# A change to a kernel

A Trainium2 kernel in raw Bass for eight cores. Each change is traced through the code before it is run; then its result is given, and at the end why.

## The inputs

From the reference program:

~~~python
kernel_name = 'mk_seq_postln_d2_jaxref_r8_812db2'
~~~

The reference program's inputs, by name, type and shape, before any split over the cores:

~~~text
L0_attn_x: float32 [4, 512, 512]
L0_attn_wq: float32 [512, 4096]
L0_attn_wk: float32 [512, 1024]
L0_attn_wv: float32 [512, 1024]
L0_attn_wo: float32 [4096, 512]
L0_ffn_w12: float32 [1024, 512]
L0_ffn_b12: float32 [1024]
L0_ffn_w3: float32 [512, 512]
L0_ffn_b3: float32 [512]
L1_attn_w_attn: float32 [512, 1536]
L1_attn_b_attn: float32 [1536]
L1_attn_w_proj: float32 [512, 512]
L1_attn_b_proj: float32 [512]
L1_ffn_w12: float32 [1024, 512]
L1_ffn_b12: float32 [1024]
L1_ffn_w3: float32 [512, 512]
L1_ffn_b3: float32 [512]
~~~

## The kernel

This version passes the check below. Parts that the changes do not touch are left out, as marked.

~~~python
import numpy as np
import concourse.bass as bass
from concourse import mybir
from contextlib import ExitStack
P = 128
CORES = 8
BATCH, SEQ, HID = 4, 512, 512
SHARE = CORES // BATCH
TT = SEQ // P
HC = HID // P
GROUPS, QH, HD = 8, 4, 128
L0_SCALE = float(HD) ** -0.5
# ... lines 13 to 24 left out
LOADS = [("kv0", "kv0", 1024), ("q0", "q0", 2048), ("kv1", "kv1", 1024), ("q1", "q1", 2048), ("o0", "o0", 2048)]
for _g in range(2, GROUPS):
    LOADS += [(f"kv{_g}", f"kv{_g % 2}", 1024), (f"q{_g}", f"q{_g % 2}", 2048),
              (f"o{_g - 1}", f"o{(_g - 1) % 2}", 2048)]
LOADS += [("up0a", "q0", 2048), ("o7", "o1", 2048), ("up0b", "q1", 2048), ("down0", "o0", 2048),
          ("key1", "kv", 2048), ("value1", "o1", 2048), ("query1", "q0", 2048), ("up1a", "q1", 2048),
          ("proj1", "o0", 2048), ("up1b", "o1", 2048), ("down1", "kv", 2048)]
SLOPES = ((2.0 ** (-2.0 ** (-(np.log2(H1) - 3)))) ** np.arange(1, H1 + 1, dtype=np.float32)).astype(np.float32)
LOAD_NO = {name: m for m, (name, _, _) in enumerate(LOADS)}
EARLY = 2
FIRST_FILL, LN_FILL, SCORES_FILL, SOFTMAX_FILL = 20, 24, 12, 12
QUERY_FILL = 10
Q0_STAGE = ((0, 512), (1, 512), (0, 0), (1, 0))
SLOT = {name: slot for name, slot, _ in LOADS}
def build(nc, x, xT, weights, b12, b12_rows, battn, bias_rows, rope, mask0, rel, ident, headscale, out):
    f32, f32r, i32 = mybir.dt.float32, mybir.dt.float32r, mybir.dt.int32
    ALU, ACT = mybir.AluOpType, mybir.ActivationFunctionType
    ctx = ExitStack()
    with ctx:
        def sb(name, shape, dt=f32):
            return ctx.enter_context(nc.sbuf_tensor(name, shape, dt))
        def sem(name):
            return ctx.enter_context(nc.semaphore(name))
        stage = sb("stage", [P, 2, 1024])
        w_h = {s: sb(f"w{s}_h", [P, HC * 512], f32r) for s in ("q0", "q1", "o0", "o1", "kv")}
        w_l = {s: sb(f"w{s}_l", [P, HC * 512], f32r) for s in ("q0", "q1", "o0", "o1", "kv")}
        xn = sb("xn", [P, TT, HID])
        xT_h = sb("xT_h", [P, HC, SEQ], f32r)
        xT_l = sb("xT_l", [P, HC, SEQ], f32r)
        k_hl = sb("k_hl", [P, 2, 2, SEQ], f32r)
        q_hl = sb("q_hl", [P, 2, 2, SEQ], f32r)
        v_hl = sb("v_hl", [P, 2, 2, TT, P], f32r)
        with nc.sbuf_tensor("pT_hl", [P, 2, 2, 7 * P], f32r) as pT_hl:
            pass
        v_pad = sb("v_pad", [P, TT, HID // PR * 3 * D1])
        v_pad_rest = sb("v_pad_rest", [P, 2 * 2 * 7 * P - TT * HID // PR * 3 * D1])
        ring = sb("ring", [P, 4, 512])
        aT_h = sb("aT_h", [P, 4, SEQ], f32r)
        aT_l = sb("aT_l", [P, 4, SEQ], f32r)
        probs_all = sb("probs", [P, 2048])
        work = sb("work", [P, 5, 512])
        tables = sb("tables", [P, 3 * SEQ])
        rel_t = sb("rel_t", [P, ROW])
        ident_t = sb("ident_t", [P, P])
        zeros_t = sb("zeros_t", [P, P])
        headscale_t = sb("headscale_t", [P, CH, 2])
        bias_t = sb("bias_t", [P, HID])
        b12_t = sb("b12_t", [P, 8])
        hb12_t = sb("hb12_t", [P, 8])
        battn_t = sb("battn_t", [P, 8])
        negmax = sb("negmax", [P, 8])
        negmax1 = sb("negmax1", [P, 12])
        sums = sb("sums", [P, 8])
        recips = sb("recips", [P, 8])
        sums1 = sb("sums1", [P, 2, H1])
        recips1 = sb("recips1", [P, 2, H1])
        stats = sb("stats", [P, 2, 6])
        meanvar = sb("meanvar", [P, 2, 2])
        newton = sb("newton", [P, 3, 2])
        k_h, k_l = k_hl[:, 0], k_hl[:, 1]
        q_h, q_l = q_hl[:, 0], q_hl[:, 1]
        pT_h, pT_l = pT_hl[:, 0], pT_hl[:, 1]
        x_raw = probs_all[:, :].rearrange("p (c s) -> p c s", c=HC)
        probs = probs_all[:, 0:1024].rearrange("p (a i k) -> p a i k", a=2, k=P)
        pT_raw = ring[:, :, :].rearrange("p a k -> p (a k)").rearrange("p (a j d k) -> p a j d k", a=2, d=2, k=P)
        cos_t, sin_t = tables[:, 0:SEQ], tables[:, SEQ:2 * SEQ]
        masks_t = tables[:, 2 * SEQ:2 * SEQ + 3 * P]
        older_t, same_T, older_T = (masks_t[:, a:a + P] for a in (0, P, 2 * P))
        bv_row, q_raw = tables[:, 0:HID], tuple(tables[:, a:a + OWN] for a in (HID, HID + OWN))
        recip_rows = tables[:, HID + 2 * OWN:HID + 3 * OWN].rearrange("p (i h d) -> p i h d", i=2, d=D1)
        work_all = work[:, :, :].rearrange("p a k -> p (a k)")
        probs_ring = [probs_all[:, 512 * a:512 * a + 512] for a in range(4)] + [ring[:, a, :] for a in (0, 1)]
        pT_ring = [work[:, a, :] for a in range(4)] + [ring[:, a, :] for a in (2, 3)]
        recipT, out1T = work[:, 4, 0:OWN], work[:, 4, OWN:2 * OWN]
        brows = stage[:, 0, :].rearrange("p (s f) -> p s f", s=2)
        gates = probs_all[:, :].rearrange("p (i s f) -> p i s f", i=2, s=2)
        tanhs = work_all[:, 0:2 * HID].rearrange("p (i s f) -> p i s f", i=2, s=2)
        k1_h, k1_l = (b[:, :, :, :].rearrange("p l b k -> p (l b) k") for b in (k_hl, q_hl))
        q1_h = v_hl[:, :, :, :, :].rearrange("p l b (e t) d -> p (l b) e (t d)", e=2)
        q1_l = (aT_h, aT_l)
        bank = [ctx.enter_context(nc.psum_tensor(f"bank{i}", [P, 512], f32)) for i in range(8)]
        A, S, T, O = bank[0:2], bank[2:4], bank[4:6], bank[6:8]
# ... lines 107 to 112 stand in the diff
        s_const = sem("constants_loaded")
        s_rel = sem("distances_loaded")
        s_hb = sem("halved_bias_ready")
        s_x = sem("x_loaded")
        s_xraw = [sem(f"x_transposed_loaded{c}") for c in range(HC)]
        s_x0_h = sem("x_transposed_high_done")
        s_x0 = sem("x_transposed_ready")
        s_stage = [sem(f"stage_full{i}") for i in range(2)]
        s_high = sem("weights_high_done")
        s_high0 = sem("first_weights_high_done")
        s_q0raw = [sem(f"first_query_weights_loaded{h}") for h in range(QH)]
        s_q0 = sem("first_head_query_weights_split")
        s_split = [sem(f"weights_split{i}") for i in range(2)]
        s_bias = sem("bias_row_loaded")
        s_bv = sem("value_bias_row_loaded")
        s_biased = sem("residual_biased")
        s_store = sem("out_stored")
        s_ln = sem("layernorm_done")
        s_tr = sem("xT_bank_full")
        s_tr_h = sem("xT_high_done")
        s_xT = sem("xT_ready")
        s_a = [sem(f"proj_bank_full{i}") for i in range(2)]
        s_a_free = [sem(f"proj_bank_free{i}") for i in range(2)]
        s_s = [sem(f"score_bank_full{i}") for i in range(2)]
        s_kv0 = sem("first_key_or_value_bank_full")
        s_k_free = sem("first_key_bank_free")
        s_t = [sem(f"transpose_bank_full{i}") for i in range(2)]
        s_o = [sem(f"out_bank_full{i}") for i in range(2)]
        s_o_free = [sem(f"out_bank_free{i}") for i in range(2)]
        s_swap = [sem(f"swapped{i}") for i in range(2)]
        s_swap_free = [sem(f"swapped_free{i}") for i in range(2)]
        s_rot = sem("rotated")
        s_rot_h = sem("rotated_high_done")
        s_k = sem("k_ready")
        s_q = sem("q_ready")
        s_vT = sem("vT_copied")
        s_v_h = sem("v_high_done")
        s_v = sem("v_ready")
        s_merged = sem("score_triangles_merged")
        s_masked = sem("scores_masked")
        s_exp = sem("exp_done")
        s_recip = sem("reciprocals_ready")
        s_p = sem("probs_ready")
        s_pT_raw = sem("pT_masked")
        s_pT_h = sem("pT_high_done")
        s_pT = sem("pT_ready")
        s_aT_h = sem("aT_high_done")
        s_aT = sem("aT_ready")
        s_wo_last = sem("last_out_bank_full")
        s_whole = sem("last_out_added")
        s_up = sem("ffn_up_bank_full")
        s_tanh = sem("ffn_tanh_done")
        s_g = sem("gated_done")
        s_g_h = sem("gated_high_done")
        s_gT = sem("gated_ready")
        s_down = sem("ffn_down_bank_full")
        s_added = sem("ffn_down_added")
        s1_own = sem("own_tokens_gathered")
        s1_vproj = sem("l1_value_bank_full")
        s1_v = sem("l1_values_ready")
        s1_kproj = sem("l1_key_bank_full")
        s1_kh = sem("l1_k_high_done")
        s1_k = sem("l1_k_ready")
        s1_qproj = sem("l1_query_bank_full")
        s1_qraw = sem("l1_q_copied")
        s1_qh = sem("l1_q_high_done")
        s1_q = sem("l1_q_ready")
        s1_s = sem("l1_scores_full")
        s1_zero = sem("l1_value_gaps_zeroed")
        s1_masked = sem("l1_scores_masked")
        s1_exp = sem("l1_exp_done")
        s1_t = sem("l1_transposes_full")
        s1_pT = [sem(f"l1_pT_copied{i}") for i in range(2)]
        s1_pv = sem("l1_quad_pv_done")
        s1_recip = sem("l1_reciprocals_ready")
        s1_rows = sem("l1_reciprocal_rows_ready")
        s1_rowsT = sem("l1_reciprocal_bank_full")
        s1_recipT = sem("l1_reciprocals_transposed")
        s1_out = sem("l1_out_normalised")
        s1_aT_h = sem("l1_aT_high_done")
# ... lines 193 to 215 left out
        FFNS = ((1, 0, (0, 1)), (2, 256, (2, 3)))
        V_BANK = (0, 1, 6, 7)
        K_BANK, Q_BANK1 = (bank[2], bank[3], bank[0], bank[1]), (T[0], T[1], O[0], O[1])
        PROJ_BANK = (O[0], bank[0])
        XT_BANK, UP_BANK, GT_BANK, DOWN_BANK = ((bank[3], O[0]), T), bank[1:3], ((bank[3], bank[0]), T), O
        def after(eng, s, count):
            if count > 0:
                eng.wait_ge(s, count)
        def word(ap):
            return ap.bitcast(f32)
        def slot_of(name):
            slot = SLOT[name]
            return ("kv", 1024 if slot == "kv1" else 0) if slot.startswith("kv") else (slot, 0)
        def split_parts(name, i):
            key, off = slot_of(name)
            half = LOADS[LOAD_NO[name]][2] // 2
            return key, slice(off + i * half, off + (i + 1) * half), stage[:, i, 0:half]
        def stage_no(name, i):
            return LOAD_NO[name] - (LOAD_NO[name] > LOAD_NO["q0"])
        def q0_parts(h):
            i, at = Q0_STAGE[h]
            return slice(h * HC * P, (h + 1) * HC * P), stage[:, i, at:at + HC * P]
        def bank_uses(b, n):
            if n == 0:
                return 0
            return 3 * n - 1 if b else max(2, 3 * n - 2)
        def q_at(n, h):
            if n == 0:
                return ((1, 0), (0, 0), (1, 1), (0, 1))[h]
            return ((1, 0), (1, 1), (0, 2 - (n == 1)), (1, 2))[h]
        def q_done(n, h):
            b, use = q_at(n, h)
            return bank_uses(b, n) + use + 1
        def v_done(n):
            return bank_uses(0, n) + 1 + (n > 1)
        T_USE = (0, 2, 3, 4)
        def t_at(n, h):
            u = 5 * n + (1 if h is None else T_USE[h])
            return u % 2, u // 2
        def slope(H):
            return float(SLOPES[H])
        UNITS = 3 * H1 // 2
        QUADS, DUOS = UNITS // 4, UNITS // 2
        RING = 6
        def heads_of(u):
            quad, r = divmod(u, 4)
            c, kind = divmod(quad, 3)
            H = c * HPC + 2 * r
            if kind == 0:
                return [(H + e, 0, slice(e * XK, (e + 1) * XK)) for e in range(2)]
            return [(H + kind - 1, 1, slice(0, YK))]
        def outs_of(c):
            return (slice(0, OWN),) if c < CH - 1 else (slice(0, P), slice(P, OWN))
        def quad_of(c, i):
            return 3 * c + (2 if c < CH - 1 or i == 1 else 0)
        def out_no(c, i):
            return c + i
        block = ctx.enter_context(nc.Block())
        @block.sync
        def _(sp):
            def load_half(name, i):
                m = LOAD_NO[name]
                cols = LOADS[m][2] // 2
                after(sp, s_split[i], m)
                sp.dma_start(stage[:, i, 0:cols], weights[name][:, i * cols:(i + 1) * cols]).then_inc(s_stage[i], 16)
            def load(name):
                for i in range(2):
                    load_half(name, i)
            def load_bias(k, used):
                after(sp, s_biased, used)
                sp.dma_start(bias_t[:, :], bias_rows[k]).then_inc(s_bias, 16)
            def load_x(c):
                sp.dma_start(x_raw[:, c, :], xT[:, c, :]).then_inc(s_xraw[c], 16)
            def load_q0(h):
                _, raw = q0_parts(h)
                sp.dma_start(raw, weights["q0"][:, h * HC * P:(h + 1) * HC * P]).then_inc(s_q0raw[h], 16)
            load_half("kv0", 0)
            for c in range(HC):
                load_x(c)
            load_q0(0)
# ... lines 296 to 305 stand in the diff
            load("kv1")
            sp.dma_start(ident_t[:, :], ident).then_inc(s_ident, 16)
            load("q1")
            sp.dma_start(xn[:, :, :], x).then_inc(s_x, 16)
            for dst, src in ((headscale_t[:, :, :], headscale), (battn_t[:, :], battn), (b12_t[:, :], b12)):
                sp.dma_start(dst, src).then_inc(s_const, 16)
            sp.dma_start(rel_t[:, :], rel).then_inc(s_rel, 16)
            load_bias(0, 0)
            for name, _, _ in LOADS[4:LOAD_NO["value1"] + 1]:
                load(name)
            sp.wait_ge(s_masked, 8 * GROUPS)
            sp.dma_start(bv_row, bias_rows[3]).then_inc(s_bv, 16)
            load_bias(1, 4)
            load("query1")
            load("up1a")
            load("proj1")
            load_bias(2, 6)
            load("up1b")
            load("down1")
            sp.wait_ge(s_split[0], len(LOADS))
            sp.dma_start(stage[:, 0, :], b12_rows).then_inc(s_rows, 16)
            for i, t in enumerate(OWN_TILES):
                sp.wait_ge(s_ln, LN_DONE[-1] + i + 1)
                sp.dma_start(out[:, i, :], xn[:, t, :]).then_inc(s_store, 16)
            sp.wait_ge(s_store, 2 * 16)
        @block.gpsimd
        def _(pool):
            highs = [0]
            def split_part(key, part, src):
                pool.sem_inc(s_seen["pool"], 1)
                for a in range(part.start, part.stop, 256):
                    piece, raw = slice(a, a + 256), src[:, a - part.start:a - part.start + 256]
                    highs[0] += 1
                    nc.gpsimd.tensor_copy(w_h[key][:, piece], raw).then_inc(s_high, 1)
                    pool.wait_ge(s_high, highs[0])
                    last = nc.gpsimd.tensor_tensor(w_l[key][:, piece], raw, word(w_h[key][:, piece]), ALU.subtract)
                return last
            def split_half(name, i):
                pool.wait_ge(s_stage[i], 16 * stage_no(name, i) + 16)
                split_part(*split_parts(name, i)).then_inc(s_split[i], 1)
            def split(name):
                for i in range(2):
                    split_half(name, i)
            def add_bias(k, transposed, tiles):
                pool.wait_ge(s_bias, 16 * k + 16)
                pool.wait_ge(s_tr, transposed)
                for t in tiles:
                    nc.gpsimd.tensor_tensor(xn[:, t, :], xn[:, t, :], bias_t[:, :], ALU.add).then_inc(s_biased, 1)
            def add_own_bias(i):
                pool.wait_ge(s_bias, 32)
# ... lines 356 to 366 stand in the diff
                    if name[0] == "k":
                        if g == 0:
                            pool.wait_ge(s_kv0, 2)
                        else:
                            pool.wait_ge(s_a[0], v_done(g))
                    elif name[0] == "q":
                        pool.wait_ge(s_a[q_at(g, 3)[0]], q_done(g, 3))
                    else:
                        pool.wait_ge(s_o[1], 4 * g + 4)
                elif name in ("up0a", "up0b"):
                    pool.wait_ge(s_a[1], q_done(LAST - (name == "up0a"), 3))
                elif name == "down0":
                    pool.wait_ge(s_o[1], 4 * (LAST - 1) + 4)
                elif name == "key1":
                    pool.wait_ge(s_a[0], v_done(LAST))
                elif name == "value1":
                    add_bias(0, 2, (0, 1))
                    pool.wait_ge(s_wo_last, TT)
                    gaps = v_pad[:, :, :].rearrange("p t (h s) -> p (t h) s", s=3 * D1)[:, :, D1:2 * D1]
                    nc.gpsimd.memset(gaps, 0.0).then_inc(s1_zero, 1)
                split(name)
            add_bias(0, 4, (2, 3))
            pool.wait_ge(s_up, 4 + 2)
            split("query1")
            add_own_bias(0)
            pool.wait_ge(s_up, 8)
            split("up1a")
            add_own_bias(1)
            pool.wait_ge(s_down, 4)
            split("proj1")
            pool.wait_ge(s1_vproj, TT)
            split("up1b")
            pool.wait_ge(s1_kproj, CH)
            split("down1")
            for c in range(CH - 1):
                pool.wait_ge(s1_recip, c + 1)
                after(pool, s1_rowsT, c)
                nc.gpsimd.tensor_copy(recip_rows, recips1[:, :, c * HPC:(c + 1) * HPC].unsqueeze(3)
                                      .to_broadcast([P, 2, HPC, D1])).then_inc(s1_rows, 1)
                pool.wait_ge(s1_out, c + 1)
                nc.gpsimd.tensor_copy(aT_h[:, c, 0:OWN], out1T).then_inc(s1_aT_h, 1)
                pool.wait_ge(s1_aT_h, c + 1)
                nc.gpsimd.tensor_tensor(aT_l[:, c, 0:OWN], out1T, word(aT_h[:, c, 0:OWN]), ALU.subtract).then_inc(s1_aT, 1)
            pool.wait_ge(s_bias, 48)
            for i, t in enumerate(OWN_TILES):
                pool.wait_ge(s2_tr, 2 * i + 2)
                nc.gpsimd.tensor_tensor(xn[:, t, :], xn[:, t, :], bias_t[:, :], ALU.add).then_inc(s_biased, 1)
        def three(out_ap, ah, al, bh, bl, first=True, last=True, skip=False):
            nc.tensor.matmul(out_ap, ah, bh, start=first, stop=False, skip_group_check=skip)
            nc.tensor.matmul(out_ap, ah, bl, start=False, stop=False, skip_group_check=skip)
            return nc.tensor.matmul(out_ap, al, bh, start=False, stop=last, skip_group_check=skip)
        def project(out_ap, name, width, col, moving, each=None, chunks=range(HC)):
            key, off = slot_of(name)
            for c in chunks:
                if each:
                    each(c)
                a = off + c * width + col
                last = three(out_ap, w_h[key][:, a:a + P], w_l[key][:, a:a + P],
                             moving(xT_h, c), moving(xT_l, c), c == 0, c == HC - 1)
            return last
        def all_tokens(part, c):
            return part[:, c, :]
        def own_tokens(part, c):
            return part[:, c, :].rearrange("p (y a s) -> p y a s", y=2, a=4)[:, :, 0:4:2, :]
        def down(out_ap, name, lo, chunks=range(4)):
            key, _ = slot_of(name)
            for c in chunks:
                last = three(out_ap, aT_h[:, c, lo:lo + P], aT_l[:, c, lo:lo + P],
                             w_h[key][:, c * 512:(c + 1) * 512], w_l[key][:, c * 512:(c + 1) * 512],
                             c == 0, c == 3)
            return last
        def k_bank(n):
            return O[1] if n < 2 else A[0]
        def v_bank(n):
            return O[0] if n == 0 else A[0]
        @block.tensor
        def _(pe):
            def weight_half_ready(name, i):
                pe.wait_ge(s_split[i], LOAD_NO[name] + 1)
            def weights_ready(name):
                for i in range(2):
                    pe.wait_ge(s_split[i], LOAD_NO[name] + 1)
            def transpose_x(ev):
                ln, tiles, _ = TRANSPOSES[ev]
                after(pe, s_xT, 2 * ev)
                if ev == 0:
                    pe.wait_ge(s_pT_raw, QH * GROUPS)
                    fill(T[0][:, 0:P], LN_FILL)
                for i, t in enumerate(tiles):
                    pe.wait_ge(s_ln, LN_DONE[ln] + i + 1)
                    for c in range(HC):
                        at = (c % 2) * 256 + i * P
                        last = nc.tensor.transpose(T[c // 2][:, at:at + P], xn[:, t, c * P:(c + 1) * P], ident_t[:, :])
                        if i == 1 and c % 2:
                            last.then_inc(s_tr, 1)
            def fill_zeros(count):
                for _ in range(count):
                    nc.tensor.matmul(T[0][:, 0:P], zeros_t[:, :], zeros_t[:, :], start=True, stop=True)
            def fill(out, count):
                for _ in range(count):
                    nc.tensor.transpose(out, ident_t[:, :], ident_t[:, :])
            def xT_chunk(ev):
                def each(c):
                    if c % 2 == 0:
                        pe.wait_ge(s_xT, 2 * ev + c // 2 + 1)
                return each
            def project_early(out_ap, name, width, moving, ev):
                w, _ = slot_of(name)
                for c in range(HC):
                    if c % 2 == 0:
                        pe.wait_ge(s_tr_h, 2 * ev + c // 2 + 1)
                    a = slice(c * width, c * width + P)
                    nc.tensor.matmul(out_ap, w_h[w][:, a], moving(xT_h, c), start=c == 0, stop=False)
                    nc.tensor.matmul(out_ap, w_l[w][:, a], moving(xT_h, c), start=False, stop=False)
                for c in range(HC):
                    xT_chunk(ev)(c)
                    nc.tensor.matmul(out_ap, w_h[w][:, c * width:c * width + P], moving(xT_l, c), start=False,
                                     stop=c == HC - 1)
            def l0_step(n):
                front, back = n < GROUPS, n > 0
                n1, p, pb = n - 1, n % 2, (n - 1) % 2
                def x_chunk(c):
                    pe.wait_ge(s_x0, c + 1)
                def k(n):
                    weight_half_ready(f"kv{n}", 0)
                    if n == 1:
                        pe.wait_ge(s_k_free, 1)
                    elif n > 1:
                        pe.wait_ge(s_a_free[0], bank_uses(0, n))
                    project(k_bank(n)[:, :], f"kv{n}", P, 0, all_tokens, x_chunk if n == 0 else None) \
                        .then_inc(s_kv0 if n < 2 else s_a[0], 1)
                def v(n):
                    weight_half_ready(f"kv{n}", 1)
                    if n > 0:
                        pe.wait_ge(s_a_free[0], v_done(n) - 1)
                    project(v_bank(n)[:, :], f"kv{n}", P, HC * P, all_tokens).then_inc(s_a[0] if n else s_kv0, 1)
                def q(n, h):
# ... lines 504 to 509 stand in the diff
                    after(pe, s_a_free[b], q_done(n, h) - 1)
                    project(A[b][:, :], f"q{n}", P, h * HC * P, all_tokens).then_inc(s_a[b], 1)
                def scores(h):
                    pe.wait_ge(s_q, 4 * n + h + 1)
                    if h == 0:
                        pe.wait_ge(s_k, n + 1)
                    for i in range(TT):
                        if i % 2 == 0:
                            after(pe, s_exp, 4 * (4 * n + h - 1) + i + 2)
                        lo = P if i == 0 else 0
                        k0 = (i - 1) * P + lo
                        last = three(S[i // 2][:, (i % 2) * 256 + lo:(i % 2) * 256 + 256],
                                     q_h[:, h % 2, i * P:(i + 1) * P], q_l[:, h % 2, i * P:(i + 1) * P],
                                     k_h[:, p, k0:(i + 1) * P], k_l[:, p, k0:(i + 1) * P])
                        if i % 2 == 1:
                            last.then_inc(s_s[i // 2], 1)
                def t_bank_free(n, h):
                    if h is None:
                        after(pe, s_pT_raw, 4 * n)
                    elif h == 2:
                        pe.wait_ge(s_v, n + 1)
                    else:
                        after(pe, s_pT_raw, 4 * n + (-1, 1, None, 2)[h])
                def transposes(n, h):
                    if n == 0 and h == 0:
                        pe.wait_ge(s_ident, 16)
                    t_bank_free(n, h)
                    b = t_at(n, h)[0]
                    if n == 0 and h == 3:
                        fill(T[b][:, 0:P], SOFTMAX_FILL)
                    pe.wait_ge(s_p, 4 * n + h + 1)
                    for i in range(TT):
                        last = nc.tensor.transpose(T[b][:, i * P:(i + 1) * P], probs[:, h % 2, i, :], ident_t[:, :])
                    last.then_inc(s_t[b], 1)
                def v_transposes():
                    pe.wait_ge(s_vT, n + 1)
                    t_bank_free(n, None)
                    b = t_at(n, None)[0]
                    for t in range(TT):
                        last = nc.tensor.transpose(T[b][:, t * P:(t + 1) * P], work[:, 4, t * P:(t + 1) * P],
                                                   ident_t[:, :])
                    last.then_inc(s_t[b], 1)
                def pv(n, h):
                    b, p = h % 2, n % 2
                    pe.wait_ge(s_pT, 4 * n + h + 1)
                    if h == 0:
                        pe.wait_ge(s_v, n + 1)
                    if n == 0 and h == 1:
                        pe.wait_ge(s_k_free, 2)
                    after(pe, s_o_free[b], 4 * n + h // 2)
                    for j in range(TT):
                        w = 2 * P if j < 3 else P
                        seg = slice(j * 2 * P, j * 2 * P + w)
                        last = three(O[b][:, j * P:j * P + w], v_hl[:, p, 0, j, :], v_hl[:, p, 1, j, :],
                                     pT_h[:, h % 2, seg], pT_l[:, h % 2, seg], j == 0, j == 3, skip=True)
                    last.then_inc(s_o[b], 1)
                def wo_tile(t):
                    b = t % 2
                    if t == 0:
                        weights_ready(f"o{n1}")
                        pe.wait_ge(s_aT, 4 * n1 + 3)
                    after(pe, s_o_free[b], 4 * n1 + 2 + t // 2)
                    if t == 0:
                        down(O[b][:, :], f"o{n1}", 0, range(3))
                        pe.wait_ge(s_aT, 4 * n1 + 4)
                        down(O[b][:, :], f"o{n1}", 0, (3,)).then_inc(s_o[b], 1)
                    else:
                        down(O[b][:, :], f"o{n1}", t * P).then_inc(s_o[b], 1)
                def wo_last(t, chunks):
                    for c in chunks:
                        if t == 0:
                            pe.wait_ge(s_aT, 4 * n1 + c + 1)
                        last = down(bank[t][:, :], f"o{n1}", t * P, (c,))
                    if chunks[-1] == HC - 1:
                        last.then_inc(s_wo_last, 1)
                def wo_chunk(c):
                    if c == 0:
                        weights_ready(f"o{n1}")
                        for b in range(2):
                            pe.wait_ge(s_a_free[b], bank_uses(b, GROUPS))
# ... lines 590 to 890 left out
        def _(act):
# ... lines 892 to 1088 left out
            def first_queries_high(h):
                part, raw = q0_parts(h)
                act.wait_ge(s_q0raw[h], 16)
                copy(w_h["q0"][:, part], raw).then_inc(s_high0, 1)
# ... lines 1093 to 1165 left out
        def _(dve):
# ... lines 1167 to 1484 left out
            def first_weights_low(name, i):
                key, part, src = split_parts(name, i)
                dve.wait_ge(s_high0, 1)
                low(w_l[key][:, part], src, w_h[key][:, part]).then_inc(s_split[i], 1)
            def first_queries_low(h):
                part, raw = q0_parts(h)
                dve.wait_ge(s_high0, h + 2)
                low(w_l["q0"][:, part], raw, w_h["q0"][:, part]).then_inc(s_split[0] if h else s_q0, 1)
# ... lines 1493 to 1668 left out
~~~

## The check

Each version is built for the chip and then run in the instruction-level simulator with its race detector on. The run must end, and the outputs must be finite and agree with the reference within bounds. A version can fail by a data race, a semaphore race, a deadlock, NaN or inf, wrong values, a read of memory that it has not written, or a refusal by the build. The simulator fills memory that was never written with NaN and refuses most reads of bytes that still belong to an earlier tile.

## Change 1, to the kernel above

~~~diff
--- before.py
+++ after.py
@@ -107,6 +107,7 @@
         S_pair = [b[:, :].rearrange("p (i d k) -> p i d k", i=2, d=2) for b in S]
         SC = bank[2], bank[3], bank[0], bank[1]
         s_ident = sem("identity_loaded")
+        s_q2 = sem("third_query_weights_split")
         s_zeros = sem("zeros_ready")
         s_rope = sem("rotary_loaded")
         s_mask = sem("mask_loaded")
@@ -296,10 +297,10 @@
             for dst, src in ((cos_t, rope[0]), (sin_t, rope[1])):
                 sp.dma_start(dst, src).then_inc(s_rope, 16)
             load_q0(1)
+            sp.wait_ge(s_split[0], 1)
+            load_q0(2)
             load_half("kv0", 1)
             sp.dma_start(masks_t, mask0).then_inc(s_mask, 16)
-            sp.wait_ge(s_split[0], 1)
-            load_q0(2)
             sp.wait_ge(s_split[1], 1)
             load_q0(3)
             sp.wait_ge(s_split[1], 2)
@@ -356,11 +357,11 @@
                 pool.wait_ge(s1_own, i + 1)
                 t = OWN_TILES[i]
                 nc.gpsimd.tensor_tensor(xn[:, t, :], xn[:, t, :], bias_t[:, :], ALU.add).then_inc(s_biased, 1)
+            pool.wait_ge(s_q0raw[2], 16)
+            split_part("q0", *q0_parts(2)).then_inc(s_q2, 1)
             split_half("kv0", 1)
-            for h in (2, 3):
-                pool.wait_ge(s_q0raw[h], 16)
-                last = split_part("q0", *q0_parts(h))
-            last.then_inc(s_split[1], 1)
+            pool.wait_ge(s_q0raw[3], 16)
+            split_part("q0", *q0_parts(3)).then_inc(s_split[1], 1)
             for name, _, _ in LOADS[EARLY:LOAD_NO["query1"]]:
                 if name[0] in "kqo" and name[-1] in "234567" and len(name) <= 3:
                     g = int(name[-1]) - 2
@@ -504,6 +505,8 @@
                     if n == h == 0:
                         fill_zeros(QUERY_FILL)
                         pe.wait_ge(s_q0, 1)
+                    elif n == 0 and h == 2:
+                        pe.wait_ge(s_q2, 1)
                     else:
                         weight_half_ready(f"q{n}", h // 2)
                     b = q_at(n, h)[0]
~~~

### Trace

1. Hunks in order.
- Adds the semaphore `s_q2`.
- On SP, `sp.wait_ge(s_split[0], 1)` and `load_q0(2)` move ahead of `load_half("kv0", 1)` and the mask DMA. This touches stage[:,0,0:512], stage[:,1,0:512], `s_q0raw[2]`, `s_stage[1]` and `s_mask`.
- On the Pool queue, the split of q0 head 2 moves before `split_half("kv0", 1)` and increments `s_q2`. Head 3 stays last and increments `s_split[1]`.
- On PE, q(0,2) waits on `s_q2` instead of `weight_half_ready("q0", 1)`.

2. Stage regions. `Q0_STAGE` gives head 0 (0,512), head 1 (1,512), head 2 (0,0), head 3 (1,0). kv0 has 1024 columns, so its halves of 512 lie at stage[:,0,0:512] and stage[:,1,0:512]. Could head 2's DMA overwrite kv0 half 0 too early? `load_q0(2)` still follows `sp.wait_ge(s_split[0], 1)`. That count comes from `first_weights_low`, which itself waits `s_high0` >= 1, so the high copy's read is behind it as well. The same regions and the same guard apply after the move.

3. Head 3 overwrites stage[:,1,0:512], which holds kv0 half 1. SP waits `s_split[1]` >= 1 first. On the Pool queue the increments are now: head 2 gives `s_q2`=1 with `s_split[1]`=0; kv0 half 1 gives `s_split[1]`=1; head 3 gives 2. Had head 2 incremented `s_split[1]`, the value 1 would have come too early, but it increments `s_q2`. The guard therefore still means that kv0 half 1 has been read.

4. Next use of stage[:,0,0:512] is kv1 half 0, with `after(sp, s_split[0], 2)`. `s_split[0]` reaches 2 by `first_queries_low(1)`, which says nothing of head 2. The kept `sp.wait_ge(s_split[1], 2)` stands before `load("kv1")`, and it is met by head 3's last subtract. Head 2's part comes earlier on that queue. Each Q7 core is strict FIFO, and each core works on its own 16 partitions for elementwise work, so an instruction complete on all cores implies the earlier ones are complete too. Head 2's reads are covered.

5. Pool counts. `highs[0]` advances by two per 512-column part, so it is 2 after head 2, 4 after kv0 half 1, 6 after head 3. Each `pool.wait_ge(s_high, highs[0])` follows its own copy, so the permutation keeps every value right. `s_stage[1]` for kv0 waits 16; for kv1, `stage_no` is 2-1=1, hence 32. Neither changes. The calls to `pool.sem_inc(s_seen["pool"], 1)` remain three here, and no printed line ties a given count to kv0.

6. Is there a circular wait? Pool now waits `s_q0raw[2]` first. SP issues that DMA once `s_split[0]` is 1. This needs kv0 half 0, loaded first of all, then the high copy on ACT and the low on DVE. The printed `first_weights_low` waits only `s_high0`. kv0 half 1 and the masks come later than before, behind that same wait. The exact queue positions on ACT and DVE are left out, but half 1 of kv0 is split by Pool, and x, rope and q0 heads 0 and 1 are all issued before the wait. SP then issues kv0 half 1 without any further wait (`after` with count 0), Pool splits it, `s_split[1]`=1 releases head 3, and 2 releases kv1. The chain runs through.

7. PE for n=0. Head 0 waits `s_q0` 1. Head 1 falls to the else branch with half 0, `s_split[0]` >= 2. Head 2 waits `s_q2` >= 1. Head 3 takes half 1, `s_split[1]` >= 2. For n=1, h=2 the `elif n == 0` fails and `weight_half_ready("q1", 1)` waits 4. Does `s_q2` cover all of head 2's weights? `q0_parts(2)` writes columns 1024 to 1536, and q(0,2) reads `h * HC * P` = 1024 onward for 512 columns. `split_part` returns its last subtract, and the high copies were waited on before it. High and low are both complete.

8. Did the dropped wait also guard something else? v(0) waits for its own half, `s_split[1]` >= 1. Bank A[1] for head 2 is guarded by `after(pe, s_a_free[b], q_done(n, h) - 1)`, with q_done(0,2)=2, so a count of 1. That line is kept. The later overwrite of slot q0 by q2 waits on head 3's bank, with `q_done(0, 3)`; matmuls complete in program order.

9. `s_q2` has a single increment and a single wait. It adds one semaphore to roughly a hundred printed; 256 exist, though some declarations are left out. No new operand shape or engine appears.

10. Weighing up: no fault was found. The riskiest access is PE's read of w_h/w_l["q0"] columns 1024:1536 before `s_split[1]` is 2, and `split_part("q0", *q0_parts(2)).then_inc(s_q2, 1)` closes it. Stage reuse is closed by `sp.wait_ge(s_split[1], 2)`. The remaining doubt lies in the unprinted order on ACT and DVE. The forecast is a pass.

Verdict before the run: it passes the check (chance of passing: 91 in 100).

### Result

The version passed the check.

## Why change 1 passed

A near version failed with a semaphore race:

~~~text
SemaphoreRace: Pool (I-225) increments semaphore 122:first_head_query_weights_split from 1 to 2 and is not ordered after PE (I-1173)'s wait for it >= 1, which can be met by DVE (I-6126) (incremented it to 1) and also by this update: on hardware the wait may pass after either.
~~~

From that version to this one:

~~~diff
--- before.py
+++ after.py
@@ -108,4 +108,5 @@
         SC = bank[2], bank[3], bank[0], bank[1]
         s_ident = sem("identity_loaded")
+        s_q2 = sem("third_query_weights_split")
         s_zeros = sem("zeros_ready")
         s_rope = sem("rotary_loaded")
@@ -358,5 +359,5 @@
                 nc.gpsimd.tensor_tensor(xn[:, t, :], xn[:, t, :], bias_t[:, :], ALU.add).then_inc(s_biased, 1)
             pool.wait_ge(s_q0raw[2], 16)
-            split_part("q0", *q0_parts(2)).then_inc(s_q0, 1)
+            split_part("q0", *q0_parts(2)).then_inc(s_q2, 1)
             split_half("kv0", 1)
             pool.wait_ge(s_q0raw[3], 16)
@@ -506,5 +507,5 @@
                         pe.wait_ge(s_q0, 1)
                     elif n == 0 and h == 2:
-                        pe.wait_ge(s_q0, 2)
+                        pe.wait_ge(s_q2, 1)
                     else:
                         weight_half_ready(f"q{n}", h // 2)
~~~

The easiest place to break was the signal that tells PE that query head 2's weights are split. The reordered Pool block splits head 2 before `split_half("kv0", 1)`, so it cannot count on `s_split[1]`, whose value 1 must still mean that kv0 half 1 has been read before `load_q0(3)`. The version gives head 2 its own semaphore: one increment, `.then_inc(s_q2, 1)`, and one wait, `pe.wait_ge(s_q2, 1)`.

The near version put that increment on `s_q0`. DVE already raises `s_q0` for head 0, and PE waits `s_q0` >= 1 before head 0's projection. Nothing orders Pool's update after that wait or after DVE's increment. The message names Pool's increment from 1 to 2 beside the DVE increment that made it 1, and says the wait may pass after either. The rule behind the message: an update that could also meet a wait must be ordered after that wait or after the increments that the wait counted. With `s_q2`, only DVE can meet the wait on `s_q0`.

Stage reuse holds too. `load_q0(2)` stays behind `sp.wait_ge(s_split[0], 1)`, and kv1's loads stay behind `sp.wait_ge(s_split[1], 2)`, met by head 3's split, which Pool issues after head 2's.

The trace in hindsight. The forecast was right. Steps 3, 7 and 9 decided it: `s_split[1]` keeps its meaning, head 2's columns 1024 to 1536 lie behind `s_q2`, and `s_q2` has a single increment and a single wait. Step 9 did not spell out that a shared `s_q0` would have raced.

The recount agrees: `highs[0]` is 2, 4 and 6; kv1 half 1 waits 32; q_done(0,2) is 2; q1 half 1 waits 4.

Step 6 rested on left-out ACT and DVE queue order; the pass settles that for the simulator only. Chip behaviour was not run.

To carry over. When a split is moved ahead of others and gets a new signal, check that no existing wait on the chosen semaphore can be met by the new increment, unless that increment is ordered after the wait or after the increments that the wait counted, and that the old counts still mean what their waiters assume.
